# Graph network layers with convolution and gated update, then thirty normalised iterations

A Trainium2 kernel in raw Bass, and a series of changes to it. Each change is traced through the code, then its result is given.

The kernel first walks the 16 graphs in a software pipeline: `steps` calls each engine's `step` so that the first layer of one graph overlaps the second layer of the graph before it. It then runs 30 iterations over 8 groups of 8 token tiles through `slots`, and some slots of iteration 0 are started early inside the last graph steps. In a slot the scalar engine computes tanh, Silu and the copy into `y_all`; the vector engine forms `u_ring`, the statistics and some normalised tiles; Pool takes the power -0.5 and normalises other tiles; PE transposes `h_ring` and multiplies by `w1_t`. The lags `LAG_S`, `LAG_V`, `LAG_P`, `LAG_A` and `LAG_T` say how many slots behind each stage works. All order between engines comes from explicit semaphores, most of whose counts follow the graph number or the running group number `s`.

## The inputs

The reference program's inputs, by name, type and shape:

~~~text
x: float32 [16, 512, 128]
adj: float32 [16, 512, 512]
L0_gnn_W: float32 [128, 128]
L0_gnn_b: float32 [128]
L0_ffn_weight: float32 [128, 128]
L0_ffn_bias: float32 [128]
L1_gnn_w_se: float32 [3, 128]
L1_gnn_b_se: float32 [3]
L1_gnn_conv1_w: float32 [128, 128, 1]
L1_gnn_bn1_g: float32 [128]
L1_gnn_bn1_b: float32 [128]
L1_gnn_bn1_m: float32 [128]
L1_gnn_bn1_v: float32 [128]
L1_gnn_conv2_w: float32 [128, 128, 17]
L1_gnn_bn2_g: float32 [128]
L1_gnn_bn2_b: float32 [128]
L1_gnn_bn2_m: float32 [128]
L1_gnn_bn2_v: float32 [128]
L1_gnn_w_msg: float32 [128, 128]
L1_gnn_b_msg: float32 [128]
L1_gnn_w_ih: float32 [384, 256]
L1_gnn_b_ih: float32 [384]
L1_gnn_w_hh: float32 [384, 128]
L1_gnn_b_hh: float32 [384]
L1_ffn_ln_w: float32 [128]
L1_ffn_ln_b: float32 [128]
L1_ffn_W: float32 [128, 128]
L1_ffn_b: float32 [128]
~~~

## The kernel

This version passes the check below. Parts that the changes do not touch are left out, as marked.

~~~python
from contextlib import ExitStack
import concourse.bass as bass
from concourse import mybir
F32 = mybir.dt.float32
BF16 = mybir.dt.bfloat16
F32R = mybir.dt.float32r
ALU = mybir.AluOpType
ACT = mybir.ActivationFunctionType
AX_X = mybir.AxisListType.X
P = 128
B, N, C = 16, 512, 128
NT = N // P
TAPS = 17
HALO = TAPS // 2
EPS = 1e-5
ITERS = 30
STEP = 0.01
GT = 8
GROUPS = B * NT // GT
GN = GT * P
NSE = 3
QUAD = 32
KD = 3 * QUAD + 3 * NSE
KB = 2 * QUAD + 1
LAG_S = 2
LAG_V = 3
LAG_P = 4
LAG_A = 5
LAG_T = 7
ACT_TILES = (1, 1, 1, 1, 1, 1, 1, 1)
DVE_TILES = (2, 2, 2, 2, 2, 2, 2, 2)
EARLY = 6
def wait(eng, sem, count):
    if not isinstance(count, int) or count > 0:
        eng.wait_ge(sem, count)
def settle(eng, passed):
    eng.sem_inc(passed, 1)
def tiles(ap):
    return ap.rearrange("p (t c) -> p t c", c=C)
def spread(col, n, width):
    return col.rearrange("p (t o) -> p t o", o=1).broadcast_to([P, n, width])
def build(nc, x, adj, w0, b0, wf, bf, w_se, b_se, conv1_w, bn1, conv2_w, bn2, w_msg, b_msg,
          w_ih, b_ih, w_hh, b_hh, ln_w, ln_b, w1, b1, out):
    with ExitStack() as ctx:
        def sb(name, shape, dt=F32):
            return ctx.enter_context(nc.sbuf_tensor(name, shape, dt))
        def sem(name):
            return ctx.enter_context(nc.semaphore(name))
        x_tok = sb("x_tok", [P, B * NT, C])
        y_all = sb("y_all", [P, B * NT, C])
        w1_t = sb("w1_t", [P, C])
        ident = sb("ident", [P, P])
        ones_bf = sb("ones_bf", [KB, P], BF16)
        bias1 = sb("bias1", [KB, NT, C], BF16)
        half_neg = sb("half_neg", [P, 8])
        f_stat = sb("f_stat", [P, 2, GT // 2, 6])
        f_var = sb("f_var", [P, 2, GT])
        f_rs = sb("f_rs", [P, 4, GT])
        phase_a = ctx.enter_context(ExitStack())
        def sba(name, shape, dt=F32):
            return phase_a.enter_context(nc.sbuf_tensor(name, shape, dt))
        def split(name, shape):
            return sba(name + "_h", shape, F32R), sba(name + "_l", shape, F32R)
        work = sba("work", [P, 20 * N])
        def piece(first, count):
            return work[:, first * N:(first + count) * N]
        adj_in = [piece(4 * p, 4).rearrange("p (t m) -> p t m", m=N) for p in range(2)]
        adj_t = [piece(8 + 4 * p, 4).rearrange("p (t n) -> p t n", n=N) for p in range(2)]
        edge = piece(16, 4).rearrange("p (t n) -> p t n", n=N)
        conv2_nat = work[:, 12 * N:12 * N + C * TAPS].rearrange("p (i k) -> p i k", k=TAPS)
        nat = tiles(work[:, 12 * N + C * TAPS:20 * N])
        N_W0, N_WF, N_W1, N_MSG, N_IH, N_HH, N_CONV1, N_SE = 0, 1, 2, 3, 4, 10, 13, 14
        CONV2, IH, HH, CONV1 = 0, TAPS, TAPS + 6, TAPS + 9
        NSPLIT = TAPS + 10
# ... lines 75 to 121 left out
        psum = ctx.enter_context(nc.psum_tensor("psum", [P, 8, N], F32))
        bank = [psum[:, i, :] for i in range(8)]
        TURN_A, TURN_B, TURN_X, TOK, CONV, CHAN, DIST_A, DIST_B = range(8)
# ... lines 125 to 189 left out
        s_r_ps = sem("s_r_ps")
        s_r = sem("s_r")
        s_z_ps = sem("s_z_ps")
        s_z = sem("s_z")
        s_gin_ps = sem("s_gin_ps")
        s_rh = sem("s_rh")
        s_n_pre = sem("s_n_pre")
        s_n = sem("s_n")
        s_x_less_n = sem("s_x_less_n")
        s_z_part = sem("s_z_part")
        s_upd = sem("s_upd")
        s_back = sem("s_back")
        s_x3 = sem("s_x3")
        f_mm = sem("f_mm")
        f_tanh = sem("f_tanh")
        f_u = sem("f_u")
        f_silu = sem("f_silu")
        f_bn = sem("f_bn")
        f_v = sem("f_v")
        f_pow = sem("f_pow")
        f_norm = sem("f_norm")
        f_norm_act = sem("f_norm_act")
        f_norm_dve = sem("f_norm_dve")
        f_turn = sem("f_turn")
        f_state = sem("f_state")
        f_out = sem("f_out")
        s_store = sem("s_store")
        s_passed_sp = sem("s_passed_sp")
        s_passed_pool = sem("s_passed_pool")
        s_passed_dve = sem("s_passed_dve")
        block = ctx.enter_context(nc.Block())
        def graph(b):
            return bass.ds(b * NT, NT)
        x_dram = x.rearrange("b (t p) c -> b p t c", p=P)
        adj_dram = adj.rearrange("b (t p) m -> b p t m", p=P)
        out_dram = out.rearrange("b (t p) c -> p (b t) c", p=P)
        def col(v):
            return v.rearrange("(p o) -> p o", o=1)
# ... lines 228 to 231 left out
        EMB_BIAS = [(1, 0, 1.0), (1, 2, 1.0), (3, 2, 1.0), (5, 0, 2.0), (5, 1, 1.0), (7, 1, 1.0)]
        EMB_CONST = [(0, 0, 1.0), (0, 2, 1.0), (1, 1, -1.0), (2, 2, 1.0), (3, 0, 1.0), (3, 1, 1.0),
                     (4, 0, 2.0), (4, 1, 1.0), (5, 2, -1.0), (6, 1, 1.0), (7, 0, 1.0), (7, 2, 1.0)]
        NSMALL = len(small) + 4
# ... lines 236 to 241 left out
        NWEIGHTS = len(weights)
        FILLS = 8
        def embedding():
            at = 3 * C
            return bank[CONV + (FILLS - 2) % 4][:, at:at + NSE].rearrange("p (q t i) -> p q t i", q=1, t=1) \
                .broadcast_to([P, 4, 3, NSE])
        def parts_se(k):
            return wse[k][:, :, 0:3 * NSE].rearrange("p q (t i) -> p q t i", i=NSE)
        def steps(eng, step):
            step(None, 0, None, 0)
            step(None, 1, 0, 1)
            for b in range(2):
                step(b, b % 2, b + 1, b + 2)
            with eng.Fori(1, B // 2 - 1) as i:
                for p in range(2):
                    step(i * 2 + p, p, i * 2 + (p + 1), i * 2 + (p + 2))
            step(B - 2, 0, B - 1, None)
            step(B - 1, 1, None, None)
            step(B, 0, None, None)
        def slots(eng, slot):
            for k in range(EARLY, GROUPS):
                slot(0, k)
            with eng.Fori(1, ITERS) as it:
                for k in range(GROUPS):
                    slot(it, k)
            for k in range(GROUPS):
                slot(ITERS, k)
        def loaded(c, q):
            return (c + 2 - q) * 16
        def later(b):
            return b is not None and not (isinstance(b, int) and b == 0)
        def exists(b):
            return b is not None and not (isinstance(b, int) and b == B)
        def dve_norms(it, j):
            return it * sum(n > 0 for n in DVE_TILES) + sum(n > 0 for n in DVE_TILES[:j])
        def ends(b, last):
            return isinstance(b, int) and b == last
        def earlier(it, k, lag):
            if k >= lag:
                if isinstance(it, int) and it == ITERS:
                    return None
                return it, k - lag, it * GROUPS + (k - lag)
            if isinstance(it, int) and it == 0:
                return None
            return it - 1, k - lag + GROUPS, (it - 1) * GROUPS + (k - lag + GROUPS)
        @block.sync
        def _(sp):
            def load(b, p):
                wait(sp, s_adj_turned, 4 * (b - 1))
                settle(sp, s_passed_sp)
                wait(sp, s_deg, 3 * (b - 1))
                settle(sp, s_passed_sp)
                sp.dma_start(adj_in[p], adj_dram[b]).then_inc(s_in[p], 16)
                sp.dma_start(x_tok[:, graph(b), :], x_dram[b]).then_inc(s_in[p], 16)
# ... lines 296 to 310 left out
            for k in range(GROUPS):
                sp.wait_ge(f_out, k + 1)
                sp.dma_start(out_dram[:, GT * k:GT * k + GT, :], y_all[:, GT * k:GT * k + GT, :]).then_inc(s_store, 16)
            sp.wait_ge(s_store, 16 * GROUPS)
        @block.gpsimd
        def _(pool):
# ... lines 317 to 319 left out
            def vectors():
                def pair(c):
                    return bcol[:, c:c + 2]
                count = [0]
                def link(ins):
                    count[0] += 1
                    ins.then_inc(s_chain, 1)
                    pool.wait_ge(s_chain, count[0])
                pool.wait_ge(s_small, 16 * NSMALL)
# ... lines 329 to 334 left out
                pool.tensor_scalar(pair(RZB), pair(S0), 0.5, None, ALU.mult)
                pool.tensor_scalar(bcol[:, HNB:HNB + 1], bcol[:, HN:HN + 1], 0.5, None, ALU.mult).then_inc(s_vectors, 1)
            def rstd(w, n):
                pool.wait_ge(s_mv[w], n + 1)
                settle(pool, s_passed_pool)
                pool.tensor_scalar(ln_ve[:, w, :], ln_mv[:, w, :, 1], 1.0, EPS, ALU.mult, ALU.add).then_inc(s_rs[w], 1)
                pool.wait_ge(s_rs[w], 2 * n + 1)
                pool.tensor_tensor(ln_rs[:, w, :], ln_ve[:, w, :], half_neg[:, 0:NT], ALU.pow).then_inc(s_rs[w], 1)
            def edges(b, p, mt):
                pool.wait_ge(s_exp, 4 * b + mt + 1)
                pool.tensor_tensor(edge[:, mt, :], edge[:, mt, :], adj_t[p][:, mt, :], ALU.mult).then_inc(s_edge_p, 1)
            def slot(it, k):
                before = earlier(it, k, LAG_P)
                if before is None:
                    return
                _, j, s = before
                pool.wait_ge(f_v, s + 1)
                wait(pool, f_norm_act, s - 3)
                pool.tensor_tensor(f_rs[:, j % 4, :], f_var[:, j % 2, :], half_neg[:, 0:GT], ALU.pow).then_inc(f_pow, 1)
                pool.wait_ge(f_pow, s + 1)
                wait(pool, f_turn, s - 3)
                t = GT - ACT_TILES[j] - DVE_TILES[j]
                pool.tensor_tensor(tiles(h_ring[j % 4])[:, 0:t, :], tiles(g_ring[j])[:, 0:t, :],
                                   spread(f_rs[:, j % 4, 0:t], t, C), ALU.mult).then_inc(f_norm, 1)
            def step(b, p, c, d):
                l1 = exists(b)
                if l1:
                    for w in range(2):
                        pool.wait_ge(s_emb_sg, 2 * b + w + 1)
                        pool.tensor_tensor(emb_f[w][0][:], emb_f[w][0][:], emb_f[w][1][:], ALU.mult).then_inc(s_emb_v, 1)
                    pool.wait_ge(s_msg_pre, b + 1)
                    wait(pool, s_nmp, b)
                    settle(pool, s_passed_pool)
                    pool.tensor_scalar(msg_tok[:], msg_pre[:], 0.0, None, ALU.max).then_inc(s_msg_tok, 1)
                if b is None:
                    rstd(0, d)
                if c is not None:
                    rstd(1, c)
                if b is None and c is not None:
                    vectors()
                if l1:
                    edges(b, p, 0)
                if ends(b, B):
                    slot(0, 4)
                if later(b):
                    rstd(3, b - 1)
                if ends(b, B):
                    slot(0, 5)
                if l1:
                    edges(b, p, 2)
                if c is not None:
                    rstd(2, c)
                if l1:
                    pool.wait_ge(s_x_conv, 2 * b + 2)
                    wait(pool, s_z_ps, b)
                    pool.tensor_tensor(x_conv[1][:], conv_pre[:], x_conv[0][:].bitcast(F32), ALU.subtract).then_inc(s_x_conv_lo, 1)
                if d is not None:
                    if b is not None:
                        rstd(0, d)
                    pool.wait_ge(s_deg, 3 * d + 3)
                    wait(pool, s_x1, d)
                    pool.tensor_tensor(deg0[:, 2, :], deg0[:, 1, :], half_neg[:, 0:NT], ALU.pow).then_inc(s_dinv, 1)
                    pool.wait_ge(s_dinv, 2 * d + 1)
                    pool.tensor_tensor(dinv[:], deg0[:, 2, :], deg0[:, 0, :], ALU.mult).then_inc(s_dinv, 1)
# ... lines 399 to 401 left out
        def _(pe):
# ... lines 403 to 407 left out
            def spread_vectors():
                pe.wait_ge(s_folded1, 1)
                pe.matmul(bank[TURN_A][0:KB, 0:C], b1_cols, ident[:], start=True, stop=True)
                for j in range(8):
                    m = pe.matmul(bank[TURN_A][0:KD, 2 * (C + j):2 * (C + j) + 1],
                                  emb_row[:, j, :, :].rearrange("o q i -> o (q i)")[:, 0:KD],
                                  ident[0:1, 0:1], start=True, stop=True)
                m.then_inc(s_rows, 1)
# ... lines 416 to 431 left out
            def w(j):
                return wt[0][:, j, :], wt[1][:, j, :]
            def product(dst, lhs, rhs, start=True, stop=True):
                pe.matmul(dst, lhs[0], rhs[0], start=start, stop=False)
                pe.matmul(dst, lhs[0], rhs[1], start=False, stop=False)
                return pe.matmul(dst, lhs[1], rhs[0], start=False, stop=stop)
            def cut(parts, first, count):
                return parts[0][:, first:first + count], parts[1][:, first:first + count]
            def turn(k, n):
                pe.wait_ge(s_norm[k], n + 1)
                for t in range(NT):
                    m = pe.transpose(bank[TURN_X][:, P * t:P * t + P], xh[:, t, :], ident[:])
                m.then_inc(s_turn[k], 1)
            def tokens(dst, lhs, weight, done):
                for t in range(NT):
                    m = pe.matmul(dst[:, C * t:C * t + C], lhs[:, P * t:P * t + P], w_full[:, weight, :], start=True, stop=True)
                m.then_inc(done, 1)
            def aggregate(q, first, last):
                for mt in range(first, last):
                    m = pe.matmul(bank[TURN_B], xs[:, mt, :], adj_t[q][:, mt, :], start=(mt == 0), stop=(mt == NT - 1))
                return m
            def adj_turn(d, p, mt):
                if mt >= 2:
                    pe.wait_ge(s_adjt_even if mt == 2 else s_adjt_odd, 2 * d + 1)
                bk = bank[TURN_A if mt % 2 == 0 else TURN_B]
                for t in range(NT):
                    m = pe.transpose(bk[:, P * t:P * t + P], adj_in[p][:, t, P * mt:P * mt + P], ident[:])
                m.then_inc(s_adj_turned, 1)
            def step(b, p, c, d):
# ... lines 461 to 463 left out
                def conv2(first, last):
                    if not l1:
                        return
                    if first == 0:
                        pe.wait_ge(s_h1_lo, b + 1)
                        wait(pe, s_conv_pre, b)
                    for k in range(first, last):
                        m = product(bank[CONV], w(CONV2 + k), cut(h_pad, k, N), start=(k == 0), stop=(k == TAPS - 1))
                    if last == TAPS:
                        m.then_inc(s_conv2, 1)
                def dist(mt):
                    if not l1:
                        return
                    if mt == 0:
                        pe.wait_ge(s_emb_lo, b + 1)
                        wait(pe, s_r, b)
                    if mt == 1:
                        wait(pe, s_z, b)
                    if mt >= 2:
                        pe.wait_ge(s_exp, 4 * b + mt - 1)
                    pe.matmul(bank[DIST_A + mt % 2], emb_m[:, P * mt:P * mt + P], emb_n[:],
                              start=True, stop=True).then_inc(s_dist, 1)
# ... lines 486 to 509 left out
                if l0:
# ... lines 511 to 513 left out
                    if l1:
                        pe.wait_ge(s_msg_pre, b + 1)
                    tokens(bank[TOK], xh_t, W0, s_agg)
                    if b is None:
# ... lines 518 to 552 left out
                if l1:
                    pe.wait_ge(s_msg_tok, b + 1)
                    for mt in range(NT):
                        if mt % 2 == 0:
# ... lines 557 to 559 left out
                        m = pe.matmul(bank[CHAN], msg_tok[:, mt, :], edge[:, mt, :], start=(mt == 0), stop=(mt == NT - 1))
                    m.then_inc(s_nmp, 1)
                if d is not None:
                    adj_turn(d, p, 2)
# ... lines 564 to 594 left out
            def slot(it, k):
                before = earlier(it, k, LAG_T)
                if before is not None:
                    i, j, s = before
                    pe.wait_ge(f_norm, s + 1)
                    pe.wait_ge(f_norm_act, s + 1)
                    if DVE_TILES[j]:
                        pe.wait_ge(f_norm_dve, dve_norms(i, j) + 1)
                    wait(pe, f_state, s - 1)
                    for t in range(GT):
                        m = pe.transpose(g_ps[j % 2][:, t // NT, P * (t % NT):P * (t % NT) + P],
                                         tiles(h_ring[j % 4])[:, t, :], ident[:])
                    m.then_inc(f_turn, 1)
                if not (isinstance(it, int) and it == 0):
                    s = (it - 1) * GROUPS + k
                    pe.wait_ge(f_state, s + 1)
                    if isinstance(it, int) and it == ITERS:
                        if k >= 2:
                            pe.wait_ge(f_out, k - 1)
                        else:
                            pe.wait_ge(f_u, ITERS * GROUPS - 1 + k)
                    else:
                        pe.wait_ge(f_u, s + GROUPS - 1)
                    for h in range(2):
                        pe.matmul(y_ps[k % 2][:, h, :], ones_bf[:], bias1[:].rearrange("p t c -> p (t c)"),
                                  start=True, stop=False, skip_group_check=True)
                        for t in range(NT):
                            m = pe.matmul(y_ps[k % 2][:, h, C * t:C * t + C], y_all[:, GT * k + NT * h + t, :], w1_t[:],
                                          start=False, stop=True, skip_group_check=True)
                    m.then_inc(f_mm, 1)
            slots(pe, slot)
        @block.scalar
        def _(act):
            act.wait_ge(s_wturn0, 1)
            act.activation(w_full[:, W0:W0 + 2, :], tiles(bank[CONV])[:, 0:2, :], ACT.Copy).then_inc(s_wfull, 1)
            def vec(c):
                return bcol[:, c:c + 1]
            def weights_high(first, last):
                for f in range(first, last):
                    act.wait_ge(s_wturn, f + 1)
                    n = min(4, NSPLIT - 4 * f)
                    ins = act.activation(wt[0][:, 4 * f:4 * f + n, :], tiles(bank[CONV + f % 4])[:, 0:n, :], ACT.Copy)
                    if f == FILLS - 2:
                        ins = act.activation(parts_se(0), embedding(), ACT.Copy)
                    ins.then_inc(s_whigh, 1)
                if last < FILLS - 1:
                    return
                act.wait_ge(s_wturn, FILLS)
                act.activation(w1_t[:], bank[CONV + (FILLS - 1) % 4][:, 0:C], ACT.Copy)
                act.activation(w_full[:, MSG, :], bank[CONV + (FILLS - 1) % 4][:, C:2 * C], ACT.Copy).then_inc(s_whigh, 1)
                act.wait_ge(s_vectors, 1)
            def adjt_even(c, q, mt):
                act.wait_ge(s_adj_turned, 4 * c + mt + 1)
                wait(act, s_edge_p, 2 * (c - 1))
                wait(act, s_edge_v, 2 * (c - 1))
                act.activation(adj_t[q][:, mt, :], bank[TURN_A], ACT.Copy).then_inc(s_adjt_even, 1)
            def exp(b, mt):
                act.wait_ge(s_dist, 4 * b + mt + 1)
                wait(act, s_nmp, b)
                act.activation(edge[:, mt, :], bank[DIST_A + mt % 2], ACT.Exp).then_inc(s_exp, 1)
            def slot(it, k):
                before = earlier(it, k, LAG_S)
                if before is not None:
                    _, j, s = before
                    act.wait_ge(f_u, s + 1)
                    act.activation(g_ring[j], u_ring[j % 2], ACT.Silu).then_inc(f_silu, 1)
                before = earlier(it, k, LAG_T)
                if before is not None:
                    _, j, s = before
                    act.wait_ge(f_turn, s + 1)
                    act.activation(y_all[:, GT * j:GT * j + GT, :].rearrange("p t c -> p (t c)"),
                                   g_ps[j % 2].rearrange("p h n -> p (h n)"), ACT.Copy).then_inc(f_state, 1)
                if not (isinstance(it, int) and it == ITERS):
                    if isinstance(it, int) and it == 0:
                        act.wait_ge(s_norm[3], GT // NT * (k + 1))
                        src = y_all[:, GT * k:GT * k + GT, :].rearrange("p t c -> p (t c)")
                    else:
                        act.wait_ge(f_mm, (it - 1) * GROUPS + k + 1)
                        src = y_ps[k % 2].rearrange("p h n -> p (h n)")
                    wait(act, f_u, it * GROUPS + k - 1)
                    act.activation(t_ring[k % 2], src, ACT.Tanh).then_inc(f_tanh, 1)
                before = earlier(it, k, LAG_A)
                if before is not None:
                    _, j, s = before
                    act.wait_ge(f_pow, s + 1)
                    wait(act, f_turn, s - 3)
                    for t in range(GT - ACT_TILES[j], GT):
                        ins = act.activation(tiles(h_ring[j % 4])[:, t, :], tiles(g_ring[j])[:, t, :], ACT.Copy,
                                             scale=f_rs[:, j % 4, t:t + 1])
                    ins.then_inc(f_norm_act, 1)
            def step(b, p, c, d):
                q = 1 - p
                l1 = exists(b)
                l0 = c is not None
                if l1:
                    act.wait_ge(s_conv1, b + 1)
                    wait(act, s_conv2, b)
                    act.activation(h_full[:], bank[CHAN], ACT.Relu, bias=vec(SH1), scale=vec(SC1))
                    act.activation(h_pad[0][:, HALO:HALO + N], bank[CHAN], ACT.Relu, bias=vec(SH1), scale=vec(SC1)).then_inc(s_h1, 1)
                    act.wait_ge(s_emb, b + 1)
                    wait(act, s_emb_lo, b)
                    for m in range(2):
                        for k in range(2):
                            j = 4 * m + 2 * k
                            ins = act.activation(emb_f[m][k][:], bank[CHAN][0:KD, :], ACT.Identity,
                                                 bias=emb_vec[:, j + 1:j + 2], scale=emb_vec[:, j:j + 1])
                        ins.then_inc(s_emb_sg, 1)
                if later(b):
                    act.wait_ge(s_n_pre, b)
                    wait(act, s_upd, b - 1)
                    act.activation(n_act[:], n_pre, ACT.Tanh, bias=vec(BN_)).then_inc(s_n, 1)
                if l0:
                    act.wait_ge(s_q, c + 1)
                    wait(act, s_ffn, c)
                    act.activation(xh_t[:], bank[TURN_B], ACT.Copy).then_inc(s_xt[0], 1)
                if ends(b, B):
                    slot(0, 4)
                    slot(0, 5)
                if l1:
                    wait(act, s_dist, 4 * b)
                    for m, emb in enumerate((emb_m, emb_n)):
                        act.wait_ge(s_emb_v, 2 * b + m + 1)
                        act.activation(emb[:], emb_f[m][0][:], ACT.Copy).then_inc(s_emb_hi, 1)
                    exp(b, 0)
                    exp(b, 1)
                if l0:
                    if b is None:
                        weights_high(0, 4)
                    act.wait_ge(s_turn[1], c + 1)
                    act.wait_ge(s_agg, c + 1)
                    act.activation(xh_t[:], bank[TURN_X], ACT.Copy, bias=1.0).then_inc(s_xt[1], 1)
                    if b is None:
                        weights_high(4, FILLS - 1)
                if l1:
                    exp(b, 2)
                    exp(b, 3)
                if ends(b, B - 1):
                    slot(0, 0)
                    slot(0, 1)
                if d is not None:
                    adjt_even(d, p, 0)
                if l1:
                    act.wait_ge(s_conv_pre, b + 1)
                    wait(act, s_z_ps, b)
                    act.activation(x_conv[0][:], conv_pre[:], ACT.Relu, bias=vec(SH2)).then_inc(s_x_conv, 1)
                    act.wait_ge(s_x_conv, 2 * b + 1)
                    act.activation(conv_pre[:], conv_pre[:], ACT.Relu, bias=vec(SH2)).then_inc(s_x_conv, 1)
                if ends(b, B - 1):
                    slot(0, 2)
                if l1:
                    act.wait_ge(s_nmp, b + 1)
                    act.activation(x_nmp[0][:], bank[CHAN], ACT.Copy).then_inc(s_x_nmp, 1)
                if d is not None:
                    adjt_even(d, p, 2)
# ... lines 749 to 754 left out
                if l0:
                    act.wait_ge(s_turn[2], c + 1)
                    if later(b):
                        act.wait_ge(s_x_less_n, b)
                    act.activation(xc[q][:], bank[TURN_X], ACT.Copy).then_inc(s_xc, 1)
                    act.activation(xc_s[0][:], bank[TURN_X], ACT.Copy).then_inc(s_xt[2], 1)
                if l1:
                    act.wait_ge(s_r_ps, b + 1)
                    act.activation(gate_r, bank[DIST_A], ACT.Tanh, bias=vec(RZB), scale=0.5).then_inc(s_r, 1)
                if l1:
                    act.wait_ge(s_z_ps, b + 1)
                    wait(act, s_z_part, b)
                    act.activation(gate_z, bank[DIST_B], ACT.Tanh, bias=vec(ZZB), scale=0.5).then_inc(s_z, 1)
            steps(act, step)
            slots(act, slot)
        @block.vector
        def _(dve):
            count = [0]
            def link(ins):
                count[0] += 1
                ins.then_inc(s_fold, 1)
                dve.wait_ge(s_fold, count[0])
            def vec(c):
                return bcol[:, c:c + 1]
            dve.memset(half_neg[:], -0.5)
            dve.memset(ident[:], 1.0).then_inc(s_const, 1)
            dve.memset(ones_bf[:], 1.0)
            dve.memset(bias1[:], 0.0)
            dve.memset(b1_cols, 0.0)
            for k in range(2):
                dve.memset(wse[k][:].bitcast(F32), 0.0)
                dve.memset(h_pad[k][:].bitcast(F32), 0.0)
            link(dve.memset(emb_row, 0.0))
            for j, t, value in EMB_CONST:
                ins = dve.memset(emb_row[:, j, :, NSE * t:NSE * t + NSE], value)
            link(ins)
            dve.wait_ge(s_first, 16 * 4)
            first = nat[:, N_W0:N_W0 + 2, :]
            link(dve.tensor_reduce(bcol[:, T0:T0 + 2], first, AX_X, ALU.add))
            link(dve.tensor_tensor(bcol[:, U0:U0 + 2], bcol[:, B0:B0 + 2], bcol[:, T0:T0 + 2], ALU.subtract))
            link(dve.tensor_scalar(bcol[:, T0:T0 + 2], bcol[:, U0:U0 + 2], 1.0 / C, None, ALU.mult))
            dve.tensor_tensor(first, first, spread(bcol[:, T0:T0 + 2], 2, C), ALU.add).then_inc(s_folded0, 1)
            def fold():
                w1_nat = nat[:, N_W1, :]
# ... lines 799 to 809 left out
                for j, t, scale in EMB_BIAS:
                    ins = dve.tensor_scalar(emb_row[:, j, :, NSE * t:NSE * t + NSE],
                                            emb_bias.rearrange("o (q i) -> o q i", q=1).broadcast_to([1, 4, NSE]),
                                            scale, None, ALU.mult)
                ins.then_inc(s_folded1, 1)
            def weights_low(first, last):
                for f in range(first, last):
                    dve.wait_ge(s_whigh, f + 1)
                    n = min(4, NSPLIT - 4 * f)
                    ins = dve.tensor_tensor(wt[1][:, 4 * f:4 * f + n, :], tiles(bank[CONV + f % 4])[:, 0:n, :],
                                            wt[0][:, 4 * f:4 * f + n, :].bitcast(F32), ALU.subtract)
                    if f == FILLS - 2:
                        ins = dve.tensor_tensor(parts_se(1), embedding(), parts_se(0).bitcast(F32), ALU.subtract)
                    ins.then_inc(s_wlow, 1)
            def take_rows():
                dve.wait_ge(s_rows, 1)
                dve.tensor_copy(emb_vec[:], bank[TURN_A][0:KD, 2 * C:2 * C + 16].rearrange("p (j o) -> p j o", o=2)[:, :, 0])
                dve.tensor_copy(part_f[:, 0, :], bank[TURN_A][0:KB, 0:C]).then_inc(s_rows_read, 1)
# ... lines 828 to 841 left out
            def x_graph(b):
                return x_tok[:, graph(b), :]
            def stats(w, n):
                settle(dve, s_passed_dve)
                for t in range(NT):
                    ins = dve.bn_stats(ln_stat[:, w, t, :], x_tok[:, bass.ds(n * NT + t, 1), :].rearrange("p t c -> p (t c)"))
                ins.then_inc(s_stat[w], 1)
                dve.wait_ge(s_stat[w], n + 1)
                settle(dve, s_passed_dve)
                for t in range(NT):
                    ins = dve.bn_aggr(ln_mv[:, w, t, :], ln_stat[:, w, t, :])
                ins.then_inc(s_mv[w], 1)
            def degree(d, p):
                dve.wait_ge(s_in[p], loaded(d, p))
                wait(dve, s_dinv, 2 * d)
                dve.tensor_reduce(deg[:], adj_in[p], AX_X, ALU.add).then_inc(s_deg, 1)
                dve.wait_ge(s_deg, 3 * d + 1)
                dve.tensor_scalar(deg0[:, 0, :], deg[:], 0.0, None, ALU.not_equal).then_inc(s_deg, 1)
                dve.scalar_tensor_tensor(out=deg0[:, 1, :], in0=deg[:], scalar=0.0, in1=deg[:],
                                         op0=ALU.is_equal, op1=ALU.add).then_inc(s_deg, 1)
            def norm(w, n):
                dve.wait_ge(s_rs[w], 2 * n + 2)
                if w == 0:
                    wait(dve, s_turn[2], n)
                elif w == 1:
                    dve.wait_ge(s_xs, n + 1)
                elif w == 2:
                    dve.wait_ge(s_turn[1], n + 1)
                for t in range(NT):
                    dst = xh[:, t:t + 1, :] if w < 3 else y_all[:, bass.ds(n * NT + t, 1), :]
                    ins = dve.tensor_scalar(dst, x_tok[:, bass.ds(n * NT + t, 1), :], ln_mv[:, w, t, 0:1],
                                            ln_rs[:, w, t:t + 1], ALU.subtract, ALU.mult)
                ins.then_inc(s_norm[w], 1)
            def adjt_odd(c, q, mt):
                dve.wait_ge(s_adj_turned, 4 * c + mt + 1)
                wait(dve, s_edge_p, 2 * (c - 1))
                dve.tensor_copy(adj_t[q][:, mt, :], bank[TURN_B]).then_inc(s_adjt_odd, 1)
            def edges(b, p, mt):
                dve.wait_ge(s_exp, 4 * b + mt + 1)
                dve.tensor_tensor(edge[:, mt, :], edge[:, mt, :], adj_t[p][:, mt, :], ALU.mult).then_inc(s_edge_v, 1)
            def slot(it, k):
                group = slice(GT * k, GT * k + GT)
                if isinstance(it, int) and it == ITERS:
                    dve.wait_ge(f_mm, (ITERS - 1) * GROUPS + k + 1)
                    dve.tensor_tensor(y_all[:, group, :], x_tok[:, group, :],
                                      y_ps[k % 2].rearrange("p h (t c) -> p (h t) c", c=C), ALU.add).then_inc(f_out, 1)
                else:
                    s = it * GROUPS + k
                    dve.wait_ge(f_tanh, s + 1)
                    wait(dve, f_silu, s - 1)
                    if isinstance(it, int) and it == 0:
                        src = y_all[:, group, :].rearrange("p t c -> p (t c)")
                    else:
                        src = y_ps[k % 2].rearrange("p h n -> p (h n)")
                    dve.scalar_tensor_tensor(out=u_ring[k % 2], in0=t_ring[k % 2], scalar=STEP, in1=src,
                                             op0=ALU.mult, op1=ALU.add).then_inc(f_u, 1)
                before = earlier(it, k, LAG_V)
                if before is not None:
                    _, j, s = before
                    dve.wait_ge(f_bn, s + 1)
                    wait(dve, f_pow, s - 1)
                    squares = f_stat[:, j % 2, :, :].rearrange("p q (o w) -> p (q o) w", w=3)[:, :, 2]
                    dve.tensor_scalar(f_var[:, j % 2, :], squares, C * EPS, None, ALU.add).then_inc(f_v, 1)
                before = earlier(it, k, LAG_S)
                if before is not None:
                    _, j, s = before
                    dve.wait_ge(f_silu, s + 1)
                    wait(dve, f_v, s - 1)
                    for q in range(GT // 2):
                        both = g_ring[j][:, 2 * C * q:2 * C * q + 2 * C].rearrange("p (o c) -> p c o", o=2)
                        ins = dve.bn_stats(f_stat[:, j % 2, q, :], both)
                    ins.then_inc(f_bn, 1)
                before = earlier(it, k, LAG_A)
                if before is not None:
                    _, j, s = before
                    dve.wait_ge(f_pow, s + 1)
                    wait(dve, f_turn, s - 3)
                    first = GT - ACT_TILES[j] - DVE_TILES[j]
                    for t in range(first, first + DVE_TILES[j]):
                        ins = dve.tensor_scalar(tiles(h_ring[j % 4])[:, t, :], tiles(g_ring[j])[:, t, :],
                                                f_rs[:, j % 4, t:t + 1], None, ALU.mult)
                    ins.then_inc(f_norm_dve, 1)
            def step(b, p, c, d):
                q = 1 - p
                l1 = exists(b)
                l0 = c is not None
                if l0:
                    dve.wait_ge(s_norm[0], c + 1)
                    dve.wait_ge(s_dinv, 2 * c + 2)
                    wait(dve, s_q, c)
                    dve.scalar_tensor_tensor(out=xs[:], in0=xh[:], scalar=1.0, in1=spread(dinv[:], NT, C),
                                             op0=ALU.add, op1=ALU.mult).then_inc(s_xs, 1)
                    if b is None:
                        fold()
                        degree(d, p)
                        stats(0, d)
                if d is not None and (b is not None or not l0):
                    degree(d, p)
                    if b is None:
                        stats(0, d)
                if l1:
                    dve.wait_ge(s_h1, b + 1)
                    wait(dve, s_conv2, b)
                    dve.tensor_tensor(h_pad[1][:, HALO:HALO + N], h_full[:], h_pad[0][:, HALO:HALO + N].bitcast(F32),
                                      ALU.subtract).then_inc(s_h1_lo, 1)
                if l1:
                    dve.wait_ge(s_msg, b + 1)
                    wait(dve, s_msg_tok, b)
                    dve.tensor_tensor(msg_pre[:], tiles(bank[TOK]),
                                      bmsg_row[:].rearrange("p (o c) -> p o c", o=1).broadcast_to([P, NT, C]),
                                      ALU.add).then_inc(s_msg_pre, 1)
                if later(b):
                    dve.wait_ge(s_r, b)
                    dve.wait_ge(s_gh_n, b)
                    wait(dve, s_n, b - 1)
                    dve.scalar_tensor_tensor(out=n_pre, in0=gate_r, scalar=1.0, in1=gh_n,
                                             op0=ALU.add, op1=ALU.mult).then_inc(s_rh, 1)
                    dve.wait_ge(s_rh, b)
                    dve.wait_ge(s_gin_ps, b)
                    dve.tensor_tensor(n_pre, n_pre, bank[TURN_A], ALU.add).then_inc(s_n_pre, 1)
                    dve.wait_ge(s_n, b)
                    dve.tensor_tensor(x_less_n[:], xc[q][:], n_act[:], ALU.subtract).then_inc(s_x_less_n, 1)
                    dve.wait_ge(s_x_less_n, b)
                    dve.wait_ge(s_z, b)
                    dve.scalar_tensor_tensor(out=x_less_n[:], in0=gate_z, scalar=1.0, in1=x_less_n[:],
                                             op0=ALU.add, op1=ALU.mult).then_inc(s_z_part, 1)
                    dve.wait_ge(s_z_part, b)
                    wait(dve, s_back, b - 1)
                    dve.scalar_tensor_tensor(out=upd[:], in0=x_less_n[:], scalar=0.5, in1=n_act[:],
                                             op0=ALU.mult, op1=ALU.add).then_inc(s_upd, 1)
                if ends(b, B):
                    slot(0, 4)
                if l1:
                    dve.wait_ge(s_emb_hi, 2 * b + 2)
                    for m, emb, first, last in ((0, emb_m, 2, 4), (1, emb_n, 1, 2), (1, emb_n, 3, 4)):
                        rows = slice(QUAD * first, min(QUAD * last, KD))
                        ins = dve.tensor_tensor(emb[rows, :], emb_f[m][0][rows, :], emb[rows, :].bitcast(F32), ALU.subtract)
                    ins.then_inc(s_emb_lo, 1)
                if l0:
                    dve.wait_ge(s_agg, c + 1)
                    dve.tensor_tensor(agg_tok[:], tiles(bank[TOK]), spread(dinv[:], NT, C), ALU.mult).then_inc(s_agg_scaled, 1)
                    dve.wait_ge(s_agg_scaled, c + 1)
                    dve.scalar_tensor_tensor(out=x_graph(c), in0=agg_tok[:], scalar=0.0, in1=x_graph(c),
                                             op0=ALU.max, op1=ALU.add).then_inc(s_x1, 1)
                    dve.wait_ge(s_x1, c + 1)
                    stats(1, c)
                if later(b):
                    dve.wait_ge(s_back, b)
                    dve.tensor_tensor(x_graph(b - 1), x_graph(b - 1), tiles(bank[TURN_X]), ALU.add).then_inc(s_x3, 1)
                if l0:
                    norm(1, c)
# ... lines 993 to 1009 left out
                if l0:
                    dve.wait_ge(s_ffn, c + 1)
                    dve.tensor_tensor(x_graph(c), x_graph(c), tiles(bank[TOK]), ALU.add).then_inc(s_x2, 1)
                    dve.wait_ge(s_x2, c + 1)
                    stats(2, c)
                if l1:
                    dve.wait_ge(s_conv2, b + 1)
                    wait(dve, s_x_conv_lo, b)
                    dve.scalar_tensor_tensor(out=conv_pre[:], in0=bank[CONV], scalar=vec(SC2), in1=xc[p][:],
                                             op0=ALU.mult, op1=ALU.add).then_inc(s_conv_pre, 1)
                if ends(b, B - 1):
                    slot(0, 2)
# ... lines 1022 to 1033 left out
                if l1:
                    dve.wait_ge(s_x_nmp, b + 1)
                    wait(dve, s_z_ps, b)
                    dve.tensor_tensor(x_nmp[1][:], bank[CHAN], x_nmp[0][:].bitcast(F32), ALU.subtract).then_inc(s_x_nmp_lo, 1)
                if ends(b, B - 1):
                    slot(0, 3)
                if l0:
                    dve.wait_ge(s_xt[2], c + 1)
                    dve.tensor_tensor(xc_s[1][:], xc[q][:], xc_s[0][:].bitcast(F32), ALU.subtract).then_inc(s_xl, 1)
                if d is not None:
                    norm(0, d)
# ... lines 1045 to 1048 left out
_INS = ['x', 'adj', 'L0_gnn_W', 'L0_gnn_b', 'L0_ffn_weight', 'L0_ffn_bias', 'L1_gnn_w_se', 'L1_gnn_b_se',
# ... lines 1050 to 1053 left out
def kernel(**inputs):
# ... lines 1055 to 1060 left out
    for name in _INS:
        a = _np.ascontiguousarray(inputs[name])
        arrays[f"in_{name}_dram"] = a
        aps[name] = nc.dram_tensor(f"in_{name}_dram", a.shape, _mybir.dt.from_np(a.dtype), kind="ExternalInput").ap()
    out = nc.dram_tensor("out_0_dram", inputs['x'].shape, _mybir.dt.float32, kind="ExternalOutput").ap()
# ... lines 1066 to 1074 left out
~~~

## The check

Each version is built for the chip and then run in the instruction-level simulator with its race detector on. The run must end, and the outputs must be finite and agree with the reference within bounds. A version can fail by a data race (a PSUM bank conflict among them), a semaphore race, a deadlock, NaN or inf, wrong values, a read of memory that it has not written, or a refusal by the build. The simulator fills memory that was never written with NaN and refuses most reads of bytes that still belong to an earlier tile.

## Change 1, to the kernel above

~~~diff
--- before.py
+++ after.py
@@ -27,8 +27,8 @@
 LAG_P = 4
 LAG_A = 5
 LAG_T = 7
-ACT_TILES = (1, 1, 1, 1, 1, 1, 1, 1)
-DVE_TILES = (2, 2, 2, 2, 2, 2, 2, 2)
+ACT_TILES = (2, 1, 1, 2, 1, 1, 2, 1)
+DVE_TILES = (0, 1, 0, 0, 1, 0, 0, 1)
 EARLY = 6
 def wait(eng, sem, count):
     if not isinstance(count, int) or count > 0:
@@ -53,7 +53,8 @@
         ones_bf = sb("ones_bf", [KB, P], BF16)
         bias1 = sb("bias1", [KB, NT, C], BF16)
         half_neg = sb("half_neg", [P, 8])
-        f_stat = sb("f_stat", [P, 2, GT // 2, 6])
+        f_stat = sb("f_stat", [P, 2, GT, 6])
+        f_mve = sb("f_mve", [P, 2, GT, 3])
         f_var = sb("f_var", [P, 2, GT])
         f_rs = sb("f_rs", [P, 4, GT])
         phase_a = ctx.enter_context(ExitStack())
@@ -205,6 +206,7 @@
         f_u = sem("f_u")
         f_silu = sem("f_silu")
         f_bn = sem("f_bn")
+        f_agg = sem("f_agg")
         f_v = sem("f_v")
         f_pow = sem("f_pow")
         f_norm = sem("f_norm")
@@ -777,6 +779,7 @@
             def vec(c):
                 return bcol[:, c:c + 1]
             dve.memset(half_neg[:], -0.5)
+            dve.memset(f_mve[:], EPS)
             dve.memset(ident[:], 1.0).then_inc(s_const, 1)
             dve.memset(ones_bf[:], 1.0)
             dve.memset(bias1[:], 0.0)
@@ -880,6 +883,16 @@
                 dve.wait_ge(s_exp, 4 * b + mt + 1)
                 dve.tensor_tensor(edge[:, mt, :], edge[:, mt, :], adj_t[p][:, mt, :], ALU.mult).then_inc(s_edge_v, 1)
             def slot(it, k):
+                before = earlier(it, k, LAG_A)
+                if before is not None and DVE_TILES[before[1]]:
+                    _, j, s = before
+                    dve.wait_ge(f_pow, s + 1)
+                    wait(dve, f_turn, s - 3)
+                    first = GT - ACT_TILES[j] - DVE_TILES[j]
+                    for t in range(first, first + DVE_TILES[j]):
+                        ins = dve.tensor_scalar(tiles(h_ring[j % 4])[:, t, :], tiles(g_ring[j])[:, t, :],
+                                                f_rs[:, j % 4, t:t + 1], None, ALU.mult)
+                    ins.then_inc(f_norm_dve, 1)
                 group = slice(GT * k, GT * k + GT)
                 if isinstance(it, int) and it == ITERS:
                     dve.wait_ge(f_mm, (ITERS - 1) * GROUPS + k + 1)
@@ -895,32 +908,32 @@
                         src = y_ps[k % 2].rearrange("p h n -> p (h n)")
                     dve.scalar_tensor_tensor(out=u_ring[k % 2], in0=t_ring[k % 2], scalar=STEP, in1=src,
                                              op0=ALU.mult, op1=ALU.add).then_inc(f_u, 1)
+                before = earlier(it, k, LAG_S)
+                if before is not None:
+                    _, j, s = before
+                    r = j % 2
+                    dve.wait_ge(f_silu, s + 1)
+                    wait(dve, f_agg, s - 1)
+                    for t in range(GT):
+                        ins = dve.bn_stats(f_stat[:, r, t, :], g_ring[j][:, C * t:C * t + C])
+                    ins.then_inc(f_bn, 1)
                 before = earlier(it, k, LAG_V)
                 if before is not None:
                     _, j, s = before
-                    dve.wait_ge(f_bn, s + 1)
+                    r = j % 2
+                    dve.wait_ge(f_agg, s + 1)
                     wait(dve, f_pow, s - 1)
-                    squares = f_stat[:, j % 2, :, :].rearrange("p q (o w) -> p (q o) w", w=3)[:, :, 2]
-                    dve.tensor_scalar(f_var[:, j % 2, :], squares, C * EPS, None, ALU.add).then_inc(f_v, 1)
+                    dve.tensor_reduce(f_var[:, r, :], f_mve[:, r, :, 1:3], AX_X, ALU.add).then_inc(f_v, 1)
                 before = earlier(it, k, LAG_S)
                 if before is not None:
                     _, j, s = before
-                    dve.wait_ge(f_silu, s + 1)
+                    r = j % 2
+                    dve.wait_ge(f_bn, s + 1)
                     wait(dve, f_v, s - 1)
-                    for q in range(GT // 2):
-                        both = g_ring[j][:, 2 * C * q:2 * C * q + 2 * C].rearrange("p (o c) -> p c o", o=2)
-                        ins = dve.bn_stats(f_stat[:, j % 2, q, :], both)
-                    ins.then_inc(f_bn, 1)
-                before = earlier(it, k, LAG_A)
-                if before is not None:
-                    _, j, s = before
-                    dve.wait_ge(f_pow, s + 1)
-                    wait(dve, f_turn, s - 3)
-                    first = GT - ACT_TILES[j] - DVE_TILES[j]
-                    for t in range(first, first + DVE_TILES[j]):
-                        ins = dve.tensor_scalar(tiles(h_ring[j % 4])[:, t, :], tiles(g_ring[j])[:, t, :],
-                                                f_rs[:, j % 4, t:t + 1], None, ALU.mult)
-                    ins.then_inc(f_norm_dve, 1)
+                    settle(dve, s_passed_dve)
+                    for t in range(GT):
+                        ins = dve.bn_aggr(f_mve[:, r, t, 0:2], f_stat[:, r, t, :])
+                    ins.then_inc(f_agg, 1)
             def step(b, p, c, d):
                 q = 1 - p
                 l1 = exists(b)
~~~

The change gives each tile its own `bn_stats` and `bn_aggr`, forms `f_var` by a `tensor_reduce` over two columns of a memset `f_mve`, redistributes tiles, and moves the vector engine's normalisation to the top of `slot`. Two things are to be checked: whether `f_var` keeps the scale that the weights in `w1_t` expect, and whether column 2 of `f_mve` holds `EPS` at every reduce.

In the kernel above, `both` interleaves two tiles, so each three-column part of `f_stat` describes one tile, and `squares`, its last column, sums squared deviations over `C` = 128 elements. With `C * EPS` added, `f_var` is 128 · (variance + EPS), Pool's `ALU.pow` leaves rstd / √128 in `f_rs`, and `w1_t` is matched to that. Now `bn_aggr` fills `f_mve[:, r, t, 0:2]`. The same operation fills `ln_mv`, to whose column 1 `rstd` adds a plain `EPS`, so column 1 is the variance itself. The `tensor_reduce` therefore gives variance + EPS, 128 times smaller, and `f_rs` is √128, about 11.3, times larger. The diff leaves `w1_t` alone.

Column 2 is set by `dve.memset(f_mve[:], EPS)` before any graph work, and `bn_aggr` writes only columns 0 and 1, so every reduce finds `EPS` there.

The scale alone is wrong. Each tile copied into `y_all` is 11.3 times too large, the product with `w1_t` grows alike while the `bias1` term does not, and the last slots add that `y_ps` to `x_tok`.

Verdict: it gives wrong values.

Result: the version gave wrong values.

~~~text
output 0 (16, 512, 128): relative error 3.641e+00 (under 2e-2 is asked for); farthest at (2, 79, 75): 31.47284698486328 for -0.5927510261535645
~~~

## Change 2, to the kernel above

~~~diff
--- before.py
+++ after.py
@@ -658,12 +658,6 @@
                     _, j, s = before
                     act.wait_ge(f_u, s + 1)
                     act.activation(g_ring[j], u_ring[j % 2], ACT.Silu).then_inc(f_silu, 1)
-                before = earlier(it, k, LAG_T)
-                if before is not None:
-                    _, j, s = before
-                    act.wait_ge(f_turn, s + 1)
-                    act.activation(y_all[:, GT * j:GT * j + GT, :].rearrange("p t c -> p (t c)"),
-                                   g_ps[j % 2].rearrange("p h n -> p (h n)"), ACT.Copy).then_inc(f_state, 1)
                 if not (isinstance(it, int) and it == ITERS):
                     if isinstance(it, int) and it == 0:
                         act.wait_ge(s_norm[3], GT // NT * (k + 1))
@@ -682,6 +676,12 @@
                         ins = act.activation(tiles(h_ring[j % 4])[:, t, :], tiles(g_ring[j])[:, t, :], ACT.Copy,
                                              scale=f_rs[:, j % 4, t:t + 1])
                     ins.then_inc(f_norm_act, 1)
+                before = earlier(it, k, LAG_T)
+                if before is not None:
+                    _, j, s = before
+                    act.wait_ge(f_turn, s + 1)
+                    act.activation(y_all[:, GT * j:GT * j + GT, :].rearrange("p t c -> p (t c)"),
+                                   g_ps[j % 2].rearrange("p h n -> p (h n)"), ACT.Copy).then_inc(f_state, 1)
             def step(b, p, c, d):
                 q = 1 - p
                 l1 = exists(b)
@@ -692,7 +692,7 @@
                     act.activation(h_full[:], bank[CHAN], ACT.Relu, bias=vec(SH1), scale=vec(SC1))
                     act.activation(h_pad[0][:, HALO:HALO + N], bank[CHAN], ACT.Relu, bias=vec(SH1), scale=vec(SC1)).then_inc(s_h1, 1)
                     act.wait_ge(s_emb, b + 1)
-                    wait(act, s_emb_lo, b)
+                    wait(act, s_emb_lo, 3 * b)
                     for m in range(2):
                         for k in range(2):
                             j = 4 * m + 2 * k
@@ -715,6 +715,9 @@
                     for m, emb in enumerate((emb_m, emb_n)):
                         act.wait_ge(s_emb_v, 2 * b + m + 1)
                         act.activation(emb[:], emb_f[m][0][:], ACT.Copy).then_inc(s_emb_hi, 1)
+                    act.wait_ge(s_msg_pre, b + 1)
+                    wait(act, s_nmp, b)
+                    act.activation(msg_tok[:], msg_pre[:], ACT.Relu).then_inc(s_msg_tok, 1)
                     exp(b, 0)
                     exp(b, 1)
                 if l0:
~~~

The change moves the scalar engine's copy into `y_all` to the end of `slot`, waits for `3 * b` on `s_emb_lo`, and adds a scalar-engine Relu from `msg_pre` into `msg_tok`. Two things are to be checked: whether the increments of `s_emb_lo` reach `3 * b` at that wait, and whether `msg_tok` has one ordered writer per graph with `s_msg_tok` counted accordingly.

The vector engine's loop writes three row ranges of low parts, but `ins.then_inc(s_emb_lo, 1)` stands after the loop, so `s_emb_lo` rises once per graph and reaches at most b, not `3 * b`, at this wait. For `b = 0` the helper `wait` emits nothing. At `b = 1` the scalar engine would wait for 3 with 1 present, and the next rise needs `s_emb_hi`, which the same step raises further down. That is a deadlock, but it lies one graph later than the next fault.

In graph 0 Pool writes `msg_tok` with `ALU.max` after `s_msg_pre` reaches 1. The added `act.activation(msg_tok[:], msg_pre[:], ACT.Relu)` waits for the same count, and `wait(act, s_nmp, b)` is empty at 0. Its latest news of Pool is `s_emb_v` at 2, raised by the second `emb_f` multiply, which Pool issues before its own `msg_tok` write. No wait covers that write, so two engines store the whole buffer unordered. `s_msg_tok` also rises twice per graph, while PE waits for `b + 1`.

Verdict: it fails with a data race.

Result: the version failed with a data race.

~~~text
RaceCondition: Single-core race (core 0)
WRITE(msg_tok) without proper synchronization with prior op WRITE(msg_tok) which is Pool instruction #29, but this WRITE is only synchronized with Pool instructions through #28.
Prior Instruction I-223 :  PL TensorScalarPtr out=[dt.float32@msg_tok_set:[[512, 128], [1, 512]]] in=[dt.float32@msg_pre_set:[[512, 128], [1, 512]], 0] op0=AluOpType.max reverse0=False op1=AluOpType.bypass reverse1=False apply_transpose=False is_tensor_scalar_addr=False is_scalar_tensor_tensor=False is_tensor_tensor_scan=False negate_second_output=False  update:S[s_msg_tok]++1
Current Instruction I-2264 : ACT Activation wait:S[s_msg_pre]>=1 out=[dt.float32@msg_tok_set:[[512, 128], [1, 512]]] in=[dt.float32@msg_pre_set:[[512, 128], [1, 512]], 0, 1, 0] func=ActivationFunctionType.Relu  update:S[s_msg_tok]++1
~~~

## Change 3, to the kernel above

~~~diff
--- before.py
+++ after.py
@@ -27,8 +27,8 @@
 LAG_P = 4
 LAG_A = 5
 LAG_T = 7
-ACT_TILES = (1, 1, 1, 1, 1, 1, 1, 1)
-DVE_TILES = (2, 2, 2, 2, 2, 2, 2, 2)
+ACT_TILES = (2, 1, 1, 2, 1, 1, 2, 1)
+DVE_TILES = (0, 1, 0, 0, 1, 0, 0, 1)
 EARLY = 6
 def wait(eng, sem, count):
     if not isinstance(count, int) or count > 0:
@@ -53,7 +53,8 @@
         ones_bf = sb("ones_bf", [KB, P], BF16)
         bias1 = sb("bias1", [KB, NT, C], BF16)
         half_neg = sb("half_neg", [P, 8])
-        f_stat = sb("f_stat", [P, 2, GT // 2, 6])
+        f_stat = sb("f_stat", [P, 2, GT, 6])
+        f_mve = sb("f_mve", [P, 2, GT, 3])
         f_var = sb("f_var", [P, 2, GT])
         f_rs = sb("f_rs", [P, 4, GT])
         phase_a = ctx.enter_context(ExitStack())
@@ -205,6 +206,7 @@
         f_u = sem("f_u")
         f_silu = sem("f_silu")
         f_bn = sem("f_bn")
+        f_agg = sem("f_agg")
         f_v = sem("f_v")
         f_pow = sem("f_pow")
         f_norm = sem("f_norm")
@@ -880,6 +882,16 @@
                 dve.wait_ge(s_exp, 4 * b + mt + 1)
                 dve.tensor_tensor(edge[:, mt, :], edge[:, mt, :], adj_t[p][:, mt, :], ALU.mult).then_inc(s_edge_v, 1)
             def slot(it, k):
+                before = earlier(it, k, LAG_A)
+                if before is not None and DVE_TILES[before[1]]:
+                    _, j, s = before
+                    dve.wait_ge(f_pow, s + 1)
+                    wait(dve, f_turn, s - 3)
+                    first = GT - ACT_TILES[j] - DVE_TILES[j]
+                    for t in range(first, first + DVE_TILES[j]):
+                        ins = dve.tensor_scalar(tiles(h_ring[j % 4])[:, t, :], tiles(g_ring[j])[:, t, :],
+                                                f_rs[:, j % 4, t:t + 1], None, ALU.mult)
+                    ins.then_inc(f_norm_dve, 1)
                 group = slice(GT * k, GT * k + GT)
                 if isinstance(it, int) and it == ITERS:
                     dve.wait_ge(f_mm, (ITERS - 1) * GROUPS + k + 1)
@@ -895,32 +907,31 @@
                         src = y_ps[k % 2].rearrange("p h n -> p (h n)")
                     dve.scalar_tensor_tensor(out=u_ring[k % 2], in0=t_ring[k % 2], scalar=STEP, in1=src,
                                              op0=ALU.mult, op1=ALU.add).then_inc(f_u, 1)
+                before = earlier(it, k, LAG_S)
+                if before is not None:
+                    _, j, s = before
+                    r = j % 2
+                    dve.wait_ge(f_silu, s + 1)
+                    wait(dve, f_agg, s - 1)
+                    for t in range(GT):
+                        ins = dve.bn_stats(f_stat[:, r, t, :], g_ring[j][:, C * t:C * t + C])
+                    ins.then_inc(f_bn, 1)
                 before = earlier(it, k, LAG_V)
                 if before is not None:
                     _, j, s = before
-                    dve.wait_ge(f_bn, s + 1)
+                    r = j % 2
+                    dve.wait_ge(f_agg, s + 1)
                     wait(dve, f_pow, s - 1)
-                    squares = f_stat[:, j % 2, :, :].rearrange("p q (o w) -> p (q o) w", w=3)[:, :, 2]
-                    dve.tensor_scalar(f_var[:, j % 2, :], squares, C * EPS, None, ALU.add).then_inc(f_v, 1)
+                    dve.tensor_reduce(f_var[:, r, :], f_mve[:, r, :, 1:3], AX_X, ALU.add).then_inc(f_v, 1)
                 before = earlier(it, k, LAG_S)
                 if before is not None:
                     _, j, s = before
-                    dve.wait_ge(f_silu, s + 1)
+                    r = j % 2
+                    dve.wait_ge(f_bn, s + 1)
                     wait(dve, f_v, s - 1)
-                    for q in range(GT // 2):
-                        both = g_ring[j][:, 2 * C * q:2 * C * q + 2 * C].rearrange("p (o c) -> p c o", o=2)
-                        ins = dve.bn_stats(f_stat[:, j % 2, q, :], both)
-                    ins.then_inc(f_bn, 1)
-                before = earlier(it, k, LAG_A)
-                if before is not None:
-                    _, j, s = before
-                    dve.wait_ge(f_pow, s + 1)
-                    wait(dve, f_turn, s - 3)
-                    first = GT - ACT_TILES[j] - DVE_TILES[j]
-                    for t in range(first, first + DVE_TILES[j]):
-                        ins = dve.tensor_scalar(tiles(h_ring[j % 4])[:, t, :], tiles(g_ring[j])[:, t, :],
-                                                f_rs[:, j % 4, t:t + 1], None, ALU.mult)
-                    ins.then_inc(f_norm_dve, 1)
+                    for t in range(GT):
+                        ins = dve.bn_aggr(f_mve[:, r, t, 0:2], f_stat[:, r, t, :])
+                    ins.then_inc(f_agg, 1)
             def step(b, p, c, d):
                 q = 1 - p
                 l1 = exists(b)
~~~

The change computes `bn_stats` and `bn_aggr` per tile, forms `f_var` by a `tensor_reduce` over columns 1 and 2 of `f_mve`, redistributes tiles, and moves the vector engine's normalisation to the top of `slot`. Two things are to be checked: whether both reduced columns of `f_mve` are written before the reduce, and whether `f_var` keeps the scale that the weights in `w1_t` expect.

`f_mve` is declared as `[P, 2, GT, 3]`, three columns per tile. Its only writer is `dve.bn_aggr(f_mve[:, r, t, 0:2], f_stat[:, r, t, :])`, which fills columns 0 and 1. Its only reader is the `tensor_reduce` over `f_mve[:, r, :, 1:3]`, which takes columns 1 and 2. `dve.wait_ge(f_agg, s + 1)` puts column 1 in place first, but no line stores to column 2: of the 16 elements reduced per partition, 8 were never written. Group 0 is aggregated in slot `k = 2` of iteration 0 and reduced in slot `k = 3`, so the first reduce already reads them. A chip would add whatever bytes lay there.

The scale is a second fault. The kernel above forms `squares` plus `C * EPS`, which is 128 times variance plus EPS, and `w1_t` is matched to that. `bn_aggr` gives the plain variance, as `rstd` shows by adding plain `EPS` to column 1 of `ln_mv`. This reaches an output only through `f_var`, so the unwritten read comes before it.

Verdict: it reads memory that it has not written, or goes out of bounds.

Result: the version read memory that it had not written, or went out of bounds.

~~~text
RuntimeError: Attempt to read data for sbuf tensor f_mve (id: 14) accessed memory that's partially uninitialized
~~~

## Change 4, to the kernel above

~~~diff
--- before.py
+++ after.py
@@ -678,10 +678,17 @@
                     _, j, s = before
                     act.wait_ge(f_pow, s + 1)
                     wait(act, f_turn, s - 3)
-                    for t in range(GT - ACT_TILES[j], GT):
+                    first = GT - ACT_TILES[j] - DVE_TILES[j]
+                    for t in range(first, first + ACT_TILES[j]):
                         ins = act.activation(tiles(h_ring[j % 4])[:, t, :], tiles(g_ring[j])[:, t, :], ACT.Copy,
                                              scale=f_rs[:, j % 4, t:t + 1])
                     ins.then_inc(f_norm_act, 1)
+                before = earlier(it, k, LAG_T)
+                if before is not None:
+                    _, j, s = before
+                    act.wait_ge(f_turn, s + 1)
+                    act.activation(y_all[:, GT * j:GT * j + GT, :].rearrange("p t c -> p (t c)"),
+                                   g_ps[j % 2].rearrange("p h n -> p (h n)"), ACT.Copy).then_inc(f_state, 1)
             def step(b, p, c, d):
                 q = 1 - p
                 l1 = exists(b)
@@ -777,6 +784,7 @@
             def vec(c):
                 return bcol[:, c:c + 1]
             dve.memset(half_neg[:], -0.5)
+            dve.memset(f_stat[:], C * EPS)
             dve.memset(ident[:], 1.0).then_inc(s_const, 1)
             dve.memset(ones_bf[:], 1.0)
             dve.memset(bias1[:], 0.0)
~~~

The change starts the scalar engine's normalised tiles at `GT - ACT_TILES[j] - DVE_TILES[j]`, adds a `LAG_T` copy into `y_all` at the end of its `slot`, and memsets `f_stat`. Two things are to be checked: whether the three engines' ranges write each tile of `h_ring` exactly once, and whether `f_state` rises once per group, as its waits assume.

With `ACT_TILES[j]` = 1 and `DVE_TILES[j]` = 2, Pool's `t` is 8 - 1 - 2 = 5, so it writes tiles 0 to 4. The vector engine's `first` is 5 and it writes tiles 5 and 6. The scalar engine's new `first` is also 5, with a range of one, so it writes tile 5 as well, and nobody writes tile 7. In slot `k = 5` both engines wait for `f_pow` at 1, and `f_turn` at `s - 3` is skipped for group 0. The vector engine's latest news of the scalar engine is `f_tanh` for group 5, issued just before that normalisation, and it never waits for `f_norm_act`. Two engines therefore store to tile 5 of `h_ring[0]` with nothing between them.

`f_state` is raised by the existing `LAG_T` copy and again by the added one, so it counts two per group where PE's `f_state` waits assume one. The first copy belongs to slot `k = 7`, and PE's read of tile 7 also needs `f_norm_dve` at 1, so both faults come after the collision in `h_ring`.

Verdict: it fails with a data race.

Result: the version failed with a data race.

~~~text
RaceCondition: Single-core race (core 0)
WRITE(h_ring0) without proper synchronization with prior op WRITE(h_ring0) which is Activation instruction #422, but this WRITE is only synchronized with Activation instructions through #421.
Prior Instruction I-2676 : ACT Activation wait:S[f_pow]>=1 out=[dt.float32@h_ring0_set+640:[[1024, 128], [1, 128]]] in=[dt.float32@g_ring0_set+640:[[1024, 128], [1, 128]], 0, dt.float32@f_rs_set+5:[[32, 128], [1, 1]], 0] func=ActivationFunctionType.Copy  update:S[f_norm_act]++1
[cut]
~~~

## Change 5, to the kernel above

~~~diff
--- before.py
+++ after.py
@@ -27,8 +27,8 @@
 LAG_P = 4
 LAG_A = 5
 LAG_T = 7
-ACT_TILES = (1, 1, 1, 1, 1, 1, 1, 1)
-DVE_TILES = (2, 2, 2, 2, 2, 2, 2, 2)
+ACT_TILES = (2, 1, 1, 2, 1, 1, 2, 1)
+DVE_TILES = (0, 1, 0, 0, 1, 0, 0, 1)
 EARLY = 6
 def wait(eng, sem, count):
     if not isinstance(count, int) or count > 0:
@@ -53,7 +53,8 @@
         ones_bf = sb("ones_bf", [KB, P], BF16)
         bias1 = sb("bias1", [KB, NT, C], BF16)
         half_neg = sb("half_neg", [P, 8])
-        f_stat = sb("f_stat", [P, 2, GT // 2, 6])
+        f_stat = sb("f_stat", [P, 2, GT, 6])
+        f_small = sb("f_small", [P, 3, GT])
         f_var = sb("f_var", [P, 2, GT])
         f_rs = sb("f_rs", [P, 4, GT])
         phase_a = ctx.enter_context(ExitStack())
@@ -205,6 +206,7 @@
         f_u = sem("f_u")
         f_silu = sem("f_silu")
         f_bn = sem("f_bn")
+        f_sm = sem("f_sm")
         f_v = sem("f_v")
         f_pow = sem("f_pow")
         f_norm = sem("f_norm")
@@ -880,6 +882,16 @@
                 dve.wait_ge(s_exp, 4 * b + mt + 1)
                 dve.tensor_tensor(edge[:, mt, :], edge[:, mt, :], adj_t[p][:, mt, :], ALU.mult).then_inc(s_edge_v, 1)
             def slot(it, k):
+                before = earlier(it, k, LAG_A)
+                if before is not None and DVE_TILES[before[1]]:
+                    _, j, s = before
+                    dve.wait_ge(f_pow, s + 1)
+                    wait(dve, f_turn, s - 3)
+                    first = GT - ACT_TILES[j] - DVE_TILES[j]
+                    for t in range(first, first + DVE_TILES[j]):
+                        ins = dve.tensor_scalar(tiles(h_ring[j % 4])[:, t, :], tiles(g_ring[j])[:, t, :],
+                                                f_rs[:, j % 4, t:t + 1], None, ALU.mult)
+                    ins.then_inc(f_norm_dve, 1)
                 group = slice(GT * k, GT * k + GT)
                 if isinstance(it, int) and it == ITERS:
                     dve.wait_ge(f_mm, (ITERS - 1) * GROUPS + k + 1)
@@ -895,32 +907,37 @@
                         src = y_ps[k % 2].rearrange("p h n -> p (h n)")
                     dve.scalar_tensor_tensor(out=u_ring[k % 2], in0=t_ring[k % 2], scalar=STEP, in1=src,
                                              op0=ALU.mult, op1=ALU.add).then_inc(f_u, 1)
-                before = earlier(it, k, LAG_V)
+                now, before = earlier(it, k, LAG_S), earlier(it, k, LAG_V)
+                def bn(first, last):
+                    if now is None:
+                        return
+                    _, j, s = now
+                    if first == 0:
+                        dve.wait_ge(f_silu, s + 1)
+                        wait(dve, f_sm, s * 2 - 2)
+                    for t in range(first, last):
+                        ins = dve.bn_stats(f_stat[:, j % 2, t, :], g_ring[j][:, C * t:C * t + C])
+                    if last == GT:
+                        ins.then_inc(f_bn, 1)
+                bn(0, 2)
                 if before is not None:
                     _, j, s = before
+                    r = j % 2
                     dve.wait_ge(f_bn, s + 1)
+                    dve.tensor_tensor(f_small[:, 0, :], f_stat[:, r, :, 1], f_stat[:, r, :, 4], ALU.subtract)
+                    dve.scalar_tensor_tensor(out=f_small[:, 1, :], in0=f_stat[:, r, :, 2], scalar=C * EPS,
+                                             in1=f_stat[:, r, :, 5], op0=ALU.add, op1=ALU.add).then_inc(f_sm, 1)
+                bn(2, 4)
+                if before is not None:
+                    dve.wait_ge(f_sm, s * 2 + 1)
+                    dve.scalar_tensor_tensor(out=f_small[:, 2, :], in0=f_small[:, 0, :], scalar=C / 4,
+                                             in1=f_small[:, 0, :], op0=ALU.mult, op1=ALU.mult).then_inc(f_sm, 1)
+                bn(4, 6)
+                if before is not None:
+                    dve.wait_ge(f_sm, s * 2 + 2)
                     wait(dve, f_pow, s - 1)
-                    squares = f_stat[:, j % 2, :, :].rearrange("p q (o w) -> p (q o) w", w=3)[:, :, 2]
-                    dve.tensor_scalar(f_var[:, j % 2, :], squares, C * EPS, None, ALU.add).then_inc(f_v, 1)
-                before = earlier(it, k, LAG_S)
-                if before is not None:
-                    _, j, s = before
-                    dve.wait_ge(f_silu, s + 1)
-                    wait(dve, f_v, s - 1)
-                    for q in range(GT // 2):
-                        both = g_ring[j][:, 2 * C * q:2 * C * q + 2 * C].rearrange("p (o c) -> p c o", o=2)
-                        ins = dve.bn_stats(f_stat[:, j % 2, q, :], both)
-                    ins.then_inc(f_bn, 1)
-                before = earlier(it, k, LAG_A)
-                if before is not None:
-                    _, j, s = before
-                    dve.wait_ge(f_pow, s + 1)
-                    wait(dve, f_turn, s - 3)
-                    first = GT - ACT_TILES[j] - DVE_TILES[j]
-                    for t in range(first, first + DVE_TILES[j]):
-                        ins = dve.tensor_scalar(tiles(h_ring[j % 4])[:, t, :], tiles(g_ring[j])[:, t, :],
-                                                f_rs[:, j % 4, t:t + 1], None, ALU.mult)
-                    ins.then_inc(f_norm_dve, 1)
+                    dve.tensor_tensor(f_var[:, r, :], f_small[:, 1, :], f_small[:, 2, :], ALU.add).then_inc(f_v, 1)
+                bn(6, GT)
             def step(b, p, c, d):
                 q = 1 - p
                 l1 = exists(b)
~~~

The change takes `bn_stats` per tile, merges the two halves through `f_small` under `f_sm` between batches of `bn_stats`, redistributes tiles, and moves the vector engine's normalisation to the top of `slot`. Two things are to be checked: whether `f_sm` and `f_bn` order every read and rewrite of the single `f_small`, and whether the merged `f_var` equals `C` times variance plus `EPS`.

In a slot the vector engine issues `bn(0, 2)`, rows 0 and 1 of `f_small` from `f_stat`, `bn(2, 4)`, row 2, `bn(4, 6)`, the `f_var` add and `bn(6, GT)`. `f_sm` rises twice per group; row 2 waits for `s * 2 + 1` and the add for `s * 2 + 2`. The next group's rewrite of `f_small` waits for `f_bn`, attached to the last `bn_stats`, which is issued behind the add. The Trainium skill ("PSUM — Partial Sum Buffer") calls the VectorE queue strict FIFO, so the add has read its rows. `f_stat[:, j % 2]` is rewritten after `f_sm` reaches `s * 2 - 2`, when group s - 2 is merged.

Each tile yields two triples of count, mean and sum of squared deviations, over 64 alternate elements each. Row 1 is columns 2 and 5 plus `C * EPS`. Row 0 is the difference d of the means, and row 2 is `C / 4` · d² = 32 d², where 64 · 64 / 128 = 32. The sum of rows 1 and 2 is 128 · (variance + `EPS`), exactly what `squares` plus `C * EPS` gave.

Verdict: it passes the check.

Result: the version passed the check.
